# A change to a kernel

A Trainium2 kernel in Tile for eight cores. Each change is traced through the code before it is run; then its result is given, and at the end why.

## The inputs

From the reference program:

~~~python
kernel_name = 'mk_adj_preln_d2_adj_r2_16781a'
_drawn_inputs = setup_float32
def setup_float32(seed: int=0):
    np.random.seed(seed)
    _w = jnp.asarray
    def _rec_inputs():
        import jax
        import jax.numpy as jnp
        _gk = jax.random.key(0)
        x = -0.0002928 + 1 * jax.random.normal(jax.random.fold_in(_gk, 1), (4096, 256), jnp.float32)
        _a = jax.random.bernoulli(jax.random.fold_in(_gk, 2), 0.000976562, (4096, 4096))
        _af = _a.astype(jnp.float32)
        adj = _af
        return (x, adj)
    x, adj = _rec_inputs()
    def _L0_gnn_setup():
        import jax, jax.numpy as jnp
        import numpy as np
        N = 4096
        D_IN = 256
        D_OUT = 256
        NEG_BIG = -9000000000000000.0
        key = jax.random.key(0)
        kx, ka, kw, kb, kn, ke = jax.random.split(key, 6)
        x = jax.random.normal(kx, (N, D_IN), dtype=jnp.float32)
        adj = (jax.random.uniform(ka, (N, N)) > 0.9).astype(jnp.float32)
        stdv = 1.0 / np.sqrt(D_OUT)
        weight = jax.random.uniform(kw, (D_IN, D_OUT), minval=-stdv, maxval=stdv, dtype=jnp.float32)
        bias = jax.random.uniform(kb, (D_OUT,), minval=-stdv, maxval=stdv, dtype=jnp.float32)
        node_w = jax.random.uniform(kn, (D_IN, 1), minval=-1.0, maxval=1.0, dtype=jnp.float32)
        stdv_e = 1.0 / np.sqrt(D_IN)
        edge_w = jax.random.uniform(ke, (D_IN, D_IN), minval=-stdv_e, maxval=stdv_e, dtype=jnp.float32)
        return {'x': x, 'adj': adj, 'weight': weight, 'bias': bias, 'node_w': node_w, 'edge_w': edge_w}
    _L0_gnn_all = _L0_gnn_setup()
    _L0_gnn_in = {k: v for k, v in _L0_gnn_all.items() if k in ('weight', 'bias', 'node_w', 'edge_w')}
    del _L0_gnn_all
    def _L1_gnn_setup():
        import jax, jax.numpy as jnp
        import numpy as np
        N = 4096
        DIN = 256
        DOUT = 256
        key = jax.random.key(0)
        k1, k2, k3 = jax.random.split(key, 3)
        H_in = jax.random.normal(k1, (N, DIN), dtype=jnp.float32)
        u = jax.random.uniform(k2, (N, N), dtype=jnp.float32)
        upper = (u < 0.005).astype(jnp.float32)
        upper = jnp.triu(upper, k=1)
        A = upper + upper.T
        limit = np.sqrt(6.0 / (DIN + DOUT)).astype(np.float32)
        W = jax.random.uniform(k3, (DIN, DOUT), dtype=jnp.float32, minval=-limit, maxval=limit)
        return {'H_in': H_in, 'A': A, 'W': W}
    _L1_gnn_all = _L1_gnn_setup()
    _L1_gnn_in = {k: v for k, v in _L1_gnn_all.items() if k in ('W',)}
    del _L1_gnn_all
    return {'x': x, 'adj': adj, 'L0_gnn_weight': _L0_gnn_in['weight'], 'L0_gnn_bias': _L0_gnn_in['bias'], 'L0_gnn_node_w': _L0_gnn_in['node_w'], 'L0_gnn_edge_w': _L0_gnn_in['edge_w'], 'L1_gnn_W': _L1_gnn_in['W']}
def setup_float32(seed=0):
    import zlib
    import numpy as np
    out = dict(_drawn_inputs(seed))
    spreads = {}
    factors = {'L0_gnn_weight': 8.0, 'L0_gnn_node_w': 8.0, 'L0_gnn_edge_w': 8.0}
    for name, (base, spread) in spreads.items():
        noise = np.random.default_rng([zlib.crc32(name.encode()), seed]).standard_normal(out[name].shape)
        drawn = base * np.exp(spread * noise) if base else spread * noise
        out[name] = jnp.asarray(drawn.astype(out[name].dtype))
    for name, factor in factors.items():
        out[name] = (out[name] * factor).astype(out[name].dtype)
    return out
def setup_inputs():
    return {k: jnp.asarray(v).astype(jnp.bfloat16) for k, v in setup_float32(0).items()}
~~~

## The kernel

This version passes the check below.

~~~python
from contextlib import ExitStack
import concourse.bass as bass
from concourse import mybir
from concourse import masks
F32 = mybir.dt.float32
BF = mybir.dt.bfloat16
ALU = mybir.AluOpType
ACT = mybir.ActivationFunctionType
AX = mybir.AxisListType
RG = [list(range(8))]
NEG = -9000000000000000.0
EPS = 1e-5
R8 = ("core_a", "core_b", "hbm")
def input_shard_spec():
    return {"adj": (R8, None), "x": (R8, None)}
def kernel(tc, ins, outs):
    with ExitStack() as es:
        _body(tc, ins, outs, es)
def _body(tc, ins, outs, es):
    nc = tc.nc
    adj, x = ins["adj"], ins["x"]
    W0, B0 = ins["L0_gnn_weight"], ins["L0_gnn_bias"]
    NW, EW, W1 = ins["L0_gnn_node_w"], ins["L0_gnn_edge_w"], ins["L1_gnn_W"]
    out = outs[0]
    V, S, T, G, SP = nc.vector, nc.scalar, nc.tensor, nc.gpsimd, nc.sync
    sb = es.enter_context(tc.sbuf_pool(name="sb", bufs=1))
    wk = es.enter_context(tc.sbuf_pool(name="wk", bufs=2))
    pse = es.enter_context(tc.psum_pool(name="pe", bufs=2))
    pst = es.enter_context(tc.psum_pool(name="pt", bufs=2))
    pso = es.enter_context(tc.psum_pool(name="po", bufs=1))
    psm = es.enter_context(tc.psum_pool(name="pm", bufs=1))
    es.enter_context(tc.manual_schedule())
    def sync_after(late, early, why):
        tc.add_manual_dep(late.ins, early.ins.name,
                          mybir.DependencyInfo(mybir.DependencyClass.Sync, mybir.DependencyReason.DATA), reason=why)
    xs = sb.tile([128, 4, 256], BF, name="xs")
    xv = x[:, :].rearrange("(t p) d -> p t d", p=128)
    SP.dma_start(out=xs[:, 0:1, :], in_=xv[:, 0:1, :])
    SP.dma_start(out=xs[:, 1:4, :], in_=xv[:, 1:4, :])
    ew = sb.tile([128, 2, 256], BF, name="ew")
    SP.dma_start(out=ew[:], in_=EW[:, :].rearrange("(a p) d -> p a d", p=128))
    adjn = [sb.tile([128, 4096], BF, name=f"adjn{t}") for t in range(4)]
    SP.dma_start(out=adjn[0][:], in_=adj[0:128, :])
    nwb = sb.tile([128, 256], BF, name="nwb")
    bb = sb.tile([128, 256], BF, name="bb")
    w0 = sb.tile([128, 2, 256], BF, name="w0")
    w1 = sb.tile([128, 2, 256], BF, name="w1")
    SP.dma_start(out=nwb[:], in_=NW[:, 0:1].rearrange("d o -> o d").broadcast_to([128, 256]))
    nc.scalar.preload_act_table_set("natural_log_exp_and_others")
    ident = sb.tile([128, 128], BF, name="ident")
    masks.make_identity(nc, ident[:])
    identf = sb.tile([128, 128], F32, name="identf")
    V.tensor_copy(identf[:], ident[:])
    onesf = sb.tile([128, 128], F32, name="onesf")
    V.memset(onesf[:], 1.0)
    epst = sb.tile([128, 1], F32, name="epst")
    V.memset(epst[:], EPS)
    hT = [sb.tile([128, 8, 256], BF, name=f"hT{t}", tag=f"hT{t}") for t in range(4)]
    hN = [sb.tile([128, 8, 256], BF, name=f"hN{t}") for t in range(4)]
    la = sb.tile([128, 8, 4], F32, name="la")
    lg = sb.tile([128, 4], F32, name="lg")
    mv1 = sb.tile([128, 4, 2], F32, name="mv1")
    r1 = sb.tile([128, 4], F32, name="r1")
    b1 = sb.tile([128, 4], F32, name="b1")
    hb = sb.tile([128, 4, 256], BF, name="hb")
    hn = sb.tile([128, 4, 256], BF, name="hn")
    hTo = sb.tile([128, 4, 256], BF, name="hTo")
    qT = sb.tile([128, 2, 512], BF, name="qT")
    mm = sb.tile([128, 2, 256], BF, name="mm")
    et = sb.tile([128, 2, 256], BF, name="et")
    def stats(t):
        st = wk.tile([128, 6], F32, name="st")
        V.bn_stats(st[:], xs[:, t, :])
        V.bn_aggr(mv1[:, t, :], st[:])
    def rstd(a, b):
        S.activation(r1[:, a:b], mv1[:, a:b, 1], ACT.Ln, bias=epst[:])
        S.activation(r1[:, a:b], r1[:, a:b], ACT.Exp, scale=-0.5)
    def norm(t):
        V.scalar_tensor_tensor(b1[:, t:t + 1], mv1[:, t, 0:1], -1.0, r1[:, t:t + 1], ALU.mult, ALU.mult)
        V.tensor_scalar(hn[:, t, :], xs[:, t, :], r1[:, t:t + 1], b1[:, t:t + 1], ALU.mult, ALU.add)
    tps = {}
    def transp(t):
        tps[t] = pst.tile([128, 2, 128], BF, name="tp", tag="pt")
        for kh in range(2):
            T.transpose(tps[t][:, kh, :], hn[:, t, kh * 128:(kh + 1) * 128], ident[:])
    def evac_h(t):
        return V.tensor_scalar(hTo[:, t, :], tps[t][:].rearrange("p a b -> p (a b)"), 0.0, None, ALU.max)
    def relu_h(t):
        V.tensor_scalar(hb[:, t, :], hn[:, t, :], 0.0, None, ALU.max)
    def q_mm(a, b):
        qp = pse.tile([128, 2, 512], F32, name="qp", tag="e")
        n = (b - a) * 128
        for k2 in range(2):
            for kh in range(2):
                T.matmul(qp[:, k2, :n], lhsT=mm[:, kh, k2 * 128:(k2 + 1) * 128],
                         rhs=hTo[:, a:b, kh * 128:(kh + 1) * 128], start=(kh == 0), stop=(kh == 1))
        V.tensor_copy(qT[:, :, a * 128:b * 128], qp[:, :, :n])
    cc0 = tc.collective(replica_groups=RG, shared_outs=[d[:] for d in hT + hN] + [la[:]], sems=9)
    cc = cc0.__enter__()
    waits = []
    def send(c, dst, src, sem):
        waits.append((dst, sem, c.remote_dma_broadcast_einops(dst[:], src, remote_sem=sem, repeat="R p f -> S p R f")))
    def settle(c):
        for dst, sem, inc in waits:
            c.wait_inc(sem, inc, acquire=[dst[:]])
        waits.clear()
    stats(0)
    rstd(0, 1)
    for t in range(1, 4):
        stats(t)
        if t == 1:
            norm(0)
            transp(0)
    rstd(1, 4)
    evac_h(0)
    send(cc, hT[0], hTo[:, 0, :], cc.sems[0])
    norm(1)
    transp(1)
    norm(2)
    transp(2)
    evac_h(1)
    send(cc, hT[1], hTo[:, 1, :], cc.sems[1])
    norm(3)
    evac_h(2)
    transp(3)
    send(cc, hT[2], hTo[:, 2, :], cc.sems[2])
    ev3 = evac_h(3)
    send(cc, hT[3], hTo[:, 3, :], cc.sems[3])
    etp = pst.tile([128, 2, 2, 128], BF, name="etp", tag="pt")
    for kh in range(2):
        for nh in range(2):
            T.transpose(etp[:, nh, kh, :], ew[:, kh, nh * 128:(nh + 1) * 128], ident[:])
    S.copy(et[:], etp[:].rearrange("p a b c -> p a (b c)"))
    mp = pse.tile([128, 2, 256], F32, name="mp", tag="e")
    for kh in range(2):
        for nh in range(2):
            T.matmul(mp[:, kh, :], lhsT=et[:, nh, kh * 128:(kh + 1) * 128], rhs=et[:, nh, :], start=(nh == 0), stop=(nh == 1))
    S.copy(mm[:], mp[:])
    for t in range(4):
        relu_h(t)
        send(cc, hN[t], hb[:, t, :], cc.sems[4 + t])
    q_mm(0, 4)
    for a, src in ((1, adj[128:256, :]),):
        sync_after(SP.dma_start(out=adjn[a][:], in_=src), ev3, "adj1 behind hT")
    for t in range(4):
        hf = wk.tile([128, 256], F32, name="hf")
        S.activation(hf[:], xs[:, t, :], ACT.Relu, bias=b1[:, t:t + 1], scale=r1[:, t:t + 1])
        jk = wk.tile([128, 256], F32, name="jk")
        V.tensor_tensor_reduce(jk[:], hf[:], nwb[:], 1.0, 0.0, ALU.mult, ALU.add, lg[:, t:t + 1])
    send(cc, la, lg[:], cc.sems[8])
    settle(cc)
    cc0.__exit__(None, None, None)
    SP.dma_start(out=bb[:], in_=B0[:].rearrange("(o d) -> o d", o=1).broadcast_to([128, 256]))
    SP.dma_start(out=w0[:], in_=W0[:, :].rearrange("(a p) d -> p a d", p=128))
    SP.dma_start(out=w1[:], in_=W1[:, :].rearrange("(a p) d -> p a d", p=128))
    adjT = sb.tile([128, 32, 512], BF, name="adjT")
    x1 = sb.tile([128, 4, 256], F32, name="x1")
    gb = sb.tile([128, 4, 256], BF, name="gb")
    dinv = sb.tile([128, 4], F32, name="dinv")
    deg4 = sb.tile([128, 4, 4], F32, name="deg4")
    deg1 = sb.tile([128, 4], F32, name="deg1")
    na = sb.tile([128, 4], F32, name="na")
    gA = [sb.tile([128, 8, 256], BF, name=f"gA{t}") for t in range(4)]
    ngm = sb.tile([128, 1], F32, name="ngm")
    cms = [sb.tile([128, 4], F32, name=f"cm{t}") for t in range(4)]
    nmxs = [sb.tile([128, 1], F32, name=f"nmx{t}") for t in range(4)]
    pss = [sb.tile([128, 4], F32, name=f"ps{t}") for t in range(4)]
    scs = [sb.tile([128, 1], F32, name=f"sc{t}") for t in range(4)]
    xbs = [sb.tile([128, 256], F32, name=f"xb{t}") for t in range(4)]
    def pview(ap, c):
        return ap.rearrange("p (r t q) -> p t r q", r=8, t=4)[:, c]
    def r8(ap):
        return ap.rearrange("p (r q) -> p r q", r=8)
    nms, eps_, ems, pbs, pts, ptts, ops, ups = {}, {}, {}, {}, {}, {}, {}, {}
    def NM(n):
        t, c = divmod(n, 4)
        nms[n] = wk.tile([128, 1024], BF, name="nm", bufs=2)
        V.tensor_scalar(r8(nms[n][:]), pview(adjn[t][:], c), 0.0, NEG, ALU.is_le, ALU.mult)
    def E(n):
        t, c = divmod(n, 4)
        ep = eps_[n] = pse.tile([128, 2, 512], F32, name="ep", tag="e")
        for hh in range(2):
            for kh in range(2):
                T.matmul(ep[:, hh, :], lhsT=qT[:, kh, t * 128:(t + 1) * 128],
                         rhs=hT[c][:, 4 * hh:4 * hh + 4, kh * 128:(kh + 1) * 128], start=(kh == 0), stop=(kh == 1))
    def MSK(n):
        t, c = divmod(n, 4)
        ems[n] = wk.tile([128, 1024], F32, name="em", bufs=6)
        V.tensor_tensor_reduce(ems[n][:], eps_[n][:].rearrange("p a b -> p (a b)"), nms[n][:],
                               1.0, -3.0e38, ALU.add, ALU.max, cms[t][:, c:c + 1])
        if c == 3:
            V.tensor_reduce(nmxs[t][:], cms[t][:], axis=AX.X, op=ALU.max, negate=True)
    def EXP(n):
        t, c = divmod(n, 4)
        pbs[n] = wk.tile([128, 1024], BF, name="pb", bufs=4)
        S.activation(pbs[n][:], ems[n][:], ACT.Exp, bias=nmxs[t][:], accum_out=pss[t][:, c:c + 1])
    def MUL(n):
        t, c = divmod(n, 4)
        (G if c == 3 else V).tensor_tensor(r8(pbs[n][:]), r8(pbs[n][:]), pview(adjn[t][:], c), ALU.mult)
    def PT(n):
        pts[n] = pst.tile([128, 8, 128], BF, name="ptp", tag="pt")
        for r in range(8):
            T.transpose(pts[n][:, r, :], pbs[n][:, r * 128:(r + 1) * 128], ident[:])
    def EV(n, eng):
        ptts[n] = wk.tile([128, 8, 128], BF, name="ptt", bufs=3)
        if eng == 0:
            S.copy(ptts[n][:], pts[n][:])
        else:
            V.tensor_copy(ptts[n][:], pts[n][:])
    def PV(n):
        t, c = divmod(n, 4)
        if c == 0:
            ops[t] = pso.tile([128, 2, 128], F32, name="op")
        for dh in range(2):
            for r in range(8):
                T.matmul(ops[t][:, dh, :], lhsT=hN[c][:, r, dh * 128:(dh + 1) * 128], rhs=ptts[n][:, r, :],
                         start=(c == 0 and r == 0 and dh == 0), stop=(c == 3 and r == 7 and dh == 1))
    def DEG(n):
        t, c = divmod(n, 4)
        dj = wk.tile([128, 1024], BF, name="dj", bufs=1)
        S.activation(dj[:], adjn[t][:, c * 1024:(c + 1) * 1024], ACT.Copy, accum_out=deg4[:, t, c:c + 1])
    def SC(t):
        V.reduce_sum(scs[t][:], pss[t][:], axis=AX.X)
        V.reciprocal(scs[t][:], scs[t][:])
        V.tensor_scalar(scs[t][:], scs[t][:], na[:, t:t + 1], None, ALU.mult)
        V.reduce_sum(deg1[:, t:t + 1], deg4[:, t, :], axis=AX.X)
        V.tensor_scalar(deg1[:, t:t + 1], deg1[:, t:t + 1], 1.0, None, ALU.add)
    def XB(t):
        G.tensor_tensor(xbs[t][:], xs[:, t, :], bb[:], ALU.add)
    ots, mvs, r2s, b2s = {}, {}, {}, {}
    def OEV(t):
        ots[t] = wk.tile([128, 2, 128], BF, name="ot")
        V.tensor_copy(ots[t][:], ops[t][:])
    def U(t):
        ups[t] = psm.tile([128, 256], F32, name="up", tag="pm")
        for dh in range(2):
            T.matmul(ups[t][:], lhsT=ots[t][:, dh, :], rhs=w0[:, dh, :], start=(dh == 0), stop=(dh == 1))
    def X1(t):
        V.scalar_tensor_tensor(x1[:, t, :], ups[t][:], scs[t][:], xbs[t][:], ALU.mult, ALU.add)
        st = wk.tile([128, 6], F32, name="st")
        mvs[t] = wk.tile([128, 2], F32, name="mv2")
        V.bn_stats(st[:], x1[:, t, :])
        V.bn_aggr(mvs[t][:], st[:])
        r2s[t] = wk.tile([128, 1], F32, name="r2")
        V.tensor_scalar(r2s[t][:], mvs[t][:, 1:2], EPS, deg1[:, t:t + 1], ALU.add, ALU.mult)
    def LNR(t):
        S.activation(r2s[t][:], r2s[t][:], ACT.Ln)
        S.activation(r2s[t][:], r2s[t][:], ACT.Exp, scale=-0.5)
    def B2(t):
        b2s[t] = wk.tile([128, 1], F32, name="b2")
        V.scalar_tensor_tensor(b2s[t][:], mvs[t][:, 0:1], -1.0, r2s[t][:], ALU.mult, ALU.mult)
    def GR(t):
        S.activation(gb[:, t, :], x1[:, t, :], ACT.Relu, bias=b2s[t][:], scale=r2s[t][:])
    for n in range(4):
        NM(n)
        E(n)
        MSK(n)
        DEG(n)
    NM(4)
    E(4)
    MSK(4)
    NM(5)
    EXP(0)
    MUL(0)
    for t in range(4):
        XB(t)
    for a in (2, 3):
        d = SP.dma_start(out=adjn[a][:], in_=adj[128 * a:128 * a + 128, :])
    for c in range(4):
        SP.dma_start_transpose(out=adjT[:, c * 8:(c + 1) * 8, :], in_=adj[:, c * 1024:(c + 1) * 1024])
    ccg0 = tc.collective(replica_groups=RG, shared_outs=[g[:] for g in gA], sems=4)
    ccg = ccg0.__enter__()
    def NODE0():
        lmx = sb.tile([128, 1], F32, name="lmx")
        V.reduce_max(lmx[:], la[:], axis=AX.XY)
        sm = psm.tile([128, 128], F32, name="smt", tag="pm")
        T.transpose(sm[:1, :], lmx[:], identf[:])
        gm = sb.tile([1, 1], F32, name="gm")
        V.reduce_max(gm[:], sm[:1, :], axis=AX.X)
        smb = psm.tile([128, 1], F32, name="smb", tag="pm")
        T.matmul(smb[:], lhsT=onesf[:1, :], rhs=gm[:], start=True, stop=True)
        V.tensor_scalar(ngm[:], smb[:], -1.0, None, ALU.mult)
    def NODE1():
        le = sb.tile([128, 32], F32, name="le")
        ls = sb.tile([128, 1], F32, name="ls")
        S.activation(le[:], la[:].rearrange("p a b -> p (a b)"), ACT.Exp, bias=ngm[:], accum_out=ls[:])
        S.activation(na[:], lg[:], ACT.Exp, bias=ngm[:])
        ssb = psm.tile([128, 1], F32, name="ssb", tag="pm")
        T.matmul(ssb[:], lhsT=onesf[:], rhs=ls[:], start=True, stop=True)
        rs = sb.tile([128, 1], F32, name="rs")
        V.reciprocal(rs[:], ssb[:])
        V.tensor_scalar(na[:], na[:], rs[:], None, ALU.mult)
    yq = []
    fills = [(t, q, dh, r) for t in range(3) for q in range(4) for dh in range(2) for r in range(8)]
    def l1mm(t, q, dh, r, stop=False):
        T.matmul(yq[q][:, dh, :], lhsT=gA[t][:, r, dh * 128:(dh + 1) * 128], rhs=adjT[:, 4 * r + t, q * 128:(q + 1) * 128],
                 start=(t == 0 and r == 0 and dh == 0), stop=stop)
    def L1(k, lim=3):
        if not yq:
            for i in range(2):
                y = pse.tile([128, 2, 512], F32, name="yp", tag="e")
                yq.extend(y[:, j, 0:256].rearrange("p (a b) -> p a b", a=2) for j in range(2))
        for _ in range(k):
            if not fills or fills[0][0] > lim:
                return
            l1mm(*fills.pop(0))
    def L1own(t):
        for dh in range(2):
            T.matmul(yq[t][:, dh, :], lhsT=gb[:, t, dh * 128:(dh + 1) * 128], rhs=ident[:], start=False, stop=False)
    for n in range(17):
        s, c = divmod(n, 4)
        if n + 5 < 16:
            E(n + 5)
        if n == 2:
            NODE0()
        if n == 3:
            NODE1()
        if n >= 5 and c == 1:
            U(s - 1)
        if n < 16:
            PT(n)
        if n >= 1:
            PV(n - 1)
        if n >= 11:
            L1(16, 0 if n < 14 else 1)
        if c == 2 and s >= 1:
            LNR(s - 1)
        if n + 1 < 16:
            EXP(n + 1)
        if n + 5 < 16:
            MSK(n + 5)
        if c == 0 and s >= 1:
            SC(s - 1)
        if c == 1 and s >= 1:
            pass
        if n + 6 < 16:
            NM(n + 6)
        if n + 1 < 16:
            MUL(n + 1)
        if c == 2 and s >= 1:
            B2(s - 1)
            GR(s - 1)
            send(ccg, gA[s - 1], gb[:, s - 1, :], ccg.sems[s - 1])
            settle(ccg)
        if 4 <= n + 4 < 16:
            DEG(n + 4)
        if n < 16:
            EV(n, 0 if c in (0, 2) and n < 12 else 1)
        if c == 0 and s >= 1:
            OEV(s - 1)
        if c == 1 and s >= 1:
            X1(s - 1)
    U(3)
    X1(3)
    LNR(3)
    B2(3)
    GR(3)
    send(ccg, gA[3], gb[:, 3, :], ccg.sems[3])
    settle(ccg)
    ccg0.__exit__(None, None, None)
    S.activation(dinv[:], deg1[:], ACT.Ln)
    S.activation(dinv[:], dinv[:], ACT.Exp, scale=-0.5)
    L1(1000)
    for t in range(4):
        L1own(t)
    ob = sb.tile([128, 4, 256], BF, name="ob")
    oA = [sb.tile([128, 8, 256], BF, name=f"oA{t}", tag=f"hT{t}") for t in range(4)]
    cco0 = tc.collective(replica_groups=RG, shared_outs=[o[:] for o in oA], sems=4)
    cco = cco0.__enter__()
    ov = out[:, :].rearrange("(r t p) d -> t p r d", r=8, p=128)
    def fin(q):
        yt = wk.tile([128, 2, 128], BF, name="yt")
        V.tensor_copy(yt[:], yq[q])
        zp = psm.tile([128, 256], F32, name="zp", tag="pm")
        for dh in range(2):
            T.matmul(zp[:], lhsT=yt[:, dh, :], rhs=w1[:, dh, :], start=(dh == 0), stop=(dh == 1))
        z = wk.tile([128, 256], F32, name="z")
        S.activation(z[:], zp[:], ACT.Relu, scale=dinv[:, q:q + 1])
        V.tensor_tensor(ob[:, q, :], z[:], x1[:, q, :], ALU.add)
        send(cco, oA[q], ob[:, q, :], cco.sems[q])
        settle(cco)
        SP.dma_start(out=ov[q], in_=oA[q][:])
    def last(q):
        for dh in range(2):
            for r in range(8):
                l1mm(3, q, dh, r, stop=(dh == 1 and r == 7))
    last(0)
    for q in range(4):
        if q < 3:
            last(q + 1)
        fin(q)
    cco0.__exit__(None, None, None)
~~~

## The check

Each version is built for the chip and then run in the instruction-level simulator with its race detector on. The run must end, and the outputs must be finite and agree with the reference within bounds. A version can fail by a data race, a semaphore race, a deadlock, NaN or inf, wrong values, a read of memory that it has not written, or a refusal by the build. The simulator fills memory that was never written with NaN and refuses most reads of bytes that still belong to an earlier tile. Tile gives a tile its slot at its first write; tiles of one tag take their slots in the order in which the code first writes them, while other ready work may be reordered; a deadlock over slots is found when the kernel is built.

## Change 1, to the kernel above

~~~diff
--- before.py
+++ after.py
@@ -36,9 +36,10 @@
     xs = sb.tile([128, 4, 256], BF, name="xs")
     xv = x[:, :].rearrange("(t p) d -> p t d", p=128)
     SP.dma_start(out=xs[:, 0:1, :], in_=xv[:, 0:1, :])
-    SP.dma_start(out=xs[:, 1:4, :], in_=xv[:, 1:4, :])
     ew = sb.tile([128, 2, 256], BF, name="ew")
+    SP.dma_start(out=xs[:, 1:2, :], in_=xv[:, 1:2, :])
     SP.dma_start(out=ew[:], in_=EW[:, :].rearrange("(a p) d -> p a d", p=128))
+    SP.dma_start(out=xs[:, 2:4, :], in_=xv[:, 2:4, :])
     adjn = [sb.tile([128, 4096], BF, name=f"adjn{t}") for t in range(4)]
     SP.dma_start(out=adjn[0][:], in_=adj[0:128, :])
     nwb = sb.tile([128, 256], BF, name="nwb")
@@ -68,10 +69,12 @@
     qT = sb.tile([128, 2, 512], BF, name="qT")
     mm = sb.tile([128, 2, 256], BF, name="mm")
     et = sb.tile([128, 2, 256], BF, name="et")
+    sts = {}
     def stats(t):
-        st = wk.tile([128, 6], F32, name="st")
-        V.bn_stats(st[:], xs[:, t, :])
-        V.bn_aggr(mv1[:, t, :], st[:])
+        sts[t] = wk.tile([128, 6], F32, name="st")
+        V.bn_stats(sts[t][:], xs[:, t, :])
+    def aggr(t):
+        V.bn_aggr(mv1[:, t, :], sts[t][:])
     def rstd(a, b):
         S.activation(r1[:, a:b], mv1[:, a:b, 1], ACT.Ln, bias=epst[:])
         S.activation(r1[:, a:b], r1[:, a:b], ACT.Exp, scale=-0.5)
@@ -86,7 +89,8 @@
     def evac_h(t):
         return V.tensor_scalar(hTo[:, t, :], tps[t][:].rearrange("p a b -> p (a b)"), 0.0, None, ALU.max)
     def relu_h(t):
-        V.tensor_scalar(hb[:, t, :], hn[:, t, :], 0.0, None, ALU.max)
+        S.activation(hb[:, t, :], xs[:, t, :], ACT.Relu, bias=b1[:, t:t + 1], scale=r1[:, t:t + 1])
+    qps = {}
     def q_mm(a, b):
         qp = pse.tile([128, 2, 512], F32, name="qp", tag="e")
         n = (b - a) * 128
@@ -94,7 +98,9 @@
             for kh in range(2):
                 T.matmul(qp[:, k2, :n], lhsT=mm[:, kh, k2 * 128:(k2 + 1) * 128],
                          rhs=hTo[:, a:b, kh * 128:(kh + 1) * 128], start=(kh == 0), stop=(kh == 1))
-        V.tensor_copy(qT[:, :, a * 128:b * 128], qp[:, :, :n])
+        qps[a] = qp
+    def q_ev(a, b):
+        V.tensor_copy(qT[:, :, a * 128:b * 128], qps[a][:, :, :(b - a) * 128])
     cc0 = tc.collective(replica_groups=RG, shared_outs=[d[:] for d in hT + hN] + [la[:]], sems=9)
     cc = cc0.__enter__()
     waits = []
@@ -105,27 +111,17 @@
             c.wait_inc(sem, inc, acquire=[dst[:]])
         waits.clear()
     stats(0)
+    aggr(0)
     rstd(0, 1)
-    for t in range(1, 4):
-        stats(t)
-        if t == 1:
-            norm(0)
-            transp(0)
-    rstd(1, 4)
+    stats(1)
+    norm(0)
+    transp(0)
+    aggr(1)
+    rstd(1, 2)
+    stats(2)
+    aggr(2)
     evac_h(0)
     send(cc, hT[0], hTo[:, 0, :], cc.sems[0])
-    norm(1)
-    transp(1)
-    norm(2)
-    transp(2)
-    evac_h(1)
-    send(cc, hT[1], hTo[:, 1, :], cc.sems[1])
-    norm(3)
-    evac_h(2)
-    transp(3)
-    send(cc, hT[2], hTo[:, 2, :], cc.sems[2])
-    ev3 = evac_h(3)
-    send(cc, hT[3], hTo[:, 3, :], cc.sems[3])
     etp = pst.tile([128, 2, 2, 128], BF, name="etp", tag="pt")
     for kh in range(2):
         for nh in range(2):
@@ -135,24 +131,33 @@
     for kh in range(2):
         for nh in range(2):
             T.matmul(mp[:, kh, :], lhsT=et[:, nh, kh * 128:(kh + 1) * 128], rhs=et[:, nh, :], start=(nh == 0), stop=(nh == 1))
+    norm(1)
+    transp(1)
+    stats(3)
+    aggr(3)
+    rstd(2, 4)
     S.copy(mm[:], mp[:])
+    evac_h(1)
+    send(cc, hT[1], hTo[:, 1, :], cc.sems[1])
+    norm(2)
+    transp(2)
+    q_mm(0, 1)
+    norm(3)
+    evac_h(2)
+    transp(3)
+    send(cc, hT[2], hTo[:, 2, :], cc.sems[2])
+    q_ev(0, 1)
+    evac_h(3)
+    send(cc, hT[3], hTo[:, 3, :], cc.sems[3])
+    q_mm(1, 4)
     for t in range(4):
         relu_h(t)
         send(cc, hN[t], hb[:, t, :], cc.sems[4 + t])
-    q_mm(0, 4)
-    for a, src in ((1, adj[128:256, :]),):
-        sync_after(SP.dma_start(out=adjn[a][:], in_=src), ev3, "adj1 behind hT")
-    for t in range(4):
+    def LOGIT(t):
         hf = wk.tile([128, 256], F32, name="hf")
         S.activation(hf[:], xs[:, t, :], ACT.Relu, bias=b1[:, t:t + 1], scale=r1[:, t:t + 1])
         jk = wk.tile([128, 256], F32, name="jk")
         V.tensor_tensor_reduce(jk[:], hf[:], nwb[:], 1.0, 0.0, ALU.mult, ALU.add, lg[:, t:t + 1])
-    send(cc, la, lg[:], cc.sems[8])
-    settle(cc)
-    cc0.__exit__(None, None, None)
-    SP.dma_start(out=bb[:], in_=B0[:].rearrange("(o d) -> o d", o=1).broadcast_to([128, 256]))
-    SP.dma_start(out=w0[:], in_=W0[:, :].rearrange("(a p) d -> p a d", p=128))
-    SP.dma_start(out=w1[:], in_=W1[:, :].rearrange("(a p) d -> p a d", p=128))
     adjT = sb.tile([128, 32, 512], BF, name="adjT")
     x1 = sb.tile([128, 4, 256], F32, name="x1")
     gb = sb.tile([128, 4, 256], BF, name="gb")
@@ -176,12 +181,13 @@
         t, c = divmod(n, 4)
         nms[n] = wk.tile([128, 1024], BF, name="nm", bufs=2)
         V.tensor_scalar(r8(nms[n][:]), pview(adjn[t][:], c), 0.0, NEG, ALU.is_le, ALU.mult)
+    last_e = {}
     def E(n):
         t, c = divmod(n, 4)
         ep = eps_[n] = pse.tile([128, 2, 512], F32, name="ep", tag="e")
         for hh in range(2):
             for kh in range(2):
-                T.matmul(ep[:, hh, :], lhsT=qT[:, kh, t * 128:(t + 1) * 128],
+                last_e[n] = T.matmul(ep[:, hh, :], lhsT=qT[:, kh, t * 128:(t + 1) * 128],
                          rhs=hT[c][:, 4 * hh:4 * hh + 4, kh * 128:(kh + 1) * 128], start=(kh == 0), stop=(kh == 1))
     def MSK(n):
         t, c = divmod(n, 4)
@@ -251,25 +257,39 @@
         V.scalar_tensor_tensor(b2s[t][:], mvs[t][:, 0:1], -1.0, r2s[t][:], ALU.mult, ALU.mult)
     def GR(t):
         S.activation(gb[:, t, :], x1[:, t, :], ACT.Relu, bias=b2s[t][:], scale=r2s[t][:])
-    for n in range(4):
+    NM(0)
+    E(0)
+    MSK(0)
+    q_ev(1, 4)
+    for n in range(1, 4):
         NM(n)
         E(n)
         MSK(n)
-        DEG(n)
+        DEG(n - 1)
+        if n == 1:
+            d1 = SP.dma_start(out=adjn[1][:], in_=adj[128:256, :])
+            sync_after(d1, last_e[1], "adj1 behind hT")
+    for t in range(4):
+        LOGIT(t)
+    EXP(0)
+    DEG(3)
     NM(4)
     E(4)
     MSK(4)
+    m0 = MUL(0)
+    d2 = SP.dma_start(out=adjn[2][:], in_=adj[256:384, :])
+    sync_after(d2, last_e[4], "adj2 behind hN0")
     NM(5)
-    EXP(0)
-    MUL(0)
-    for t in range(4):
-        XB(t)
-    for a in (2, 3):
-        d = SP.dma_start(out=adjn[a][:], in_=adj[128 * a:128 * a + 128, :])
-    for c in range(4):
+    send(cc, la, lg[:], cc.sems[8])
+    settle(cc)
+    cc0.__exit__(None, None, None)
+    SP.dma_start_transpose(out=adjT[:, 0:8, :], in_=adj[:, 0:1024])
+    SP.dma_start(out=bb[:], in_=B0[:].rearrange("(o d) -> o d", o=1).broadcast_to([128, 256]))
+    SP.dma_start(out=w0[:], in_=W0[:, :].rearrange("(a p) d -> p a d", p=128))
+    SP.dma_start(out=adjn[3][:], in_=adj[384:512, :])
+    SP.dma_start(out=w1[:], in_=W1[:, :].rearrange("(a p) d -> p a d", p=128))
+    for c in range(1, 4):
         SP.dma_start_transpose(out=adjT[:, c * 8:(c + 1) * 8, :], in_=adj[:, c * 1024:(c + 1) * 1024])
-    ccg0 = tc.collective(replica_groups=RG, shared_outs=[g[:] for g in gA], sems=4)
-    ccg = ccg0.__enter__()
     def NODE0():
         lmx = sb.tile([128, 1], F32, name="lmx")
         V.reduce_max(lmx[:], la[:], axis=AX.XY)
@@ -307,7 +327,18 @@
     def L1own(t):
         for dh in range(2):
             T.matmul(yq[t][:, dh, :], lhsT=gb[:, t, dh * 128:(dh + 1) * 128], rhs=ident[:], start=False, stop=False)
+    ccg0 = ccg = None
+    def sendg(t):
+        send(ccg, gA[t], gb[:, t, :], ccg.sems[t])
+        settle(ccg)
     for n in range(17):
+        if n == 4:
+            for t in range(4):
+                XB(t)
+        if n == 7:
+            ccg0 = tc.collective(replica_groups=RG, shared_outs=[g[:] for g in gA], sems=4)
+            ccg = ccg0.__enter__()
+            sendg(0)
         s, c = divmod(n, 4)
         if n + 5 < 16:
             E(n + 5)
@@ -340,8 +371,8 @@
         if c == 2 and s >= 1:
             B2(s - 1)
             GR(s - 1)
-            send(ccg, gA[s - 1], gb[:, s - 1, :], ccg.sems[s - 1])
-            settle(ccg)
+            if n > 7:
+                sendg(s - 1)
         if 4 <= n + 4 < 16:
             DEG(n + 4)
         if n < 16:
~~~

### Trace

1. Hunks in order.
- Loads: `xs` is split into tiles 0, 1, 2:4, with `ew` between them on SP.
- `stats` is split into `stats`/`aggr`, with tag `st` (2 slots) kept in `sts`.
- `relu_h` moves to ScalarE and reads `xs`, `b1`, `r1`.
- `q_mm` is split into `q_mm`/`q_ev`; `qps` holds PSUM tag `e` (2 slots of 2 banks).
- The prologue is reordered: `etp` (tag `pt`) now sits between `transp(0)` and `transp(1)`, and `q_mm` is called as (0,1) and (1,4).
- The logits become `LOGIT(t)`. The `la` send, `settle(cc)`, the exit of `cc0`, and the `bb`/`w0`/`w1` loads leave their old place.
- `E` records `last_e[n]`.
- The score prologue is rewritten: E(0..4), `q_ev(1,4)`, DEG(n-1), the `adjn[1]` and `adjn[2]` loads with manual deps, LOGIT, EXP(0), MUL(0), NM(5). The `la` send, `settle(cc)` and the exit follow all of these.
- `ccg0` opens at n == 7 with `sendg(0)`; later sends go through `sendg`. XB moves to n == 4.

2. Loads. `xs[:, 0:1]`, `xs[:, 1:2]` and `xs[:, 2:4]` cover tiles 0 to 3 with nothing missing. `stats(2)` and `stats(3)` read what the third load writes. Closed.

3. `st` slots. The order is stats(0), aggr(0), stats(1), aggr(1), stats(2), aggr(2), stats(3), aggr(3). Tile 2 reuses slot 0 after `V.bn_aggr(mv1[:, t, :], sts[t][:])` for t=0. `rstd(1, 2)` follows aggr(1), and `rstd(2, 4)` follows aggr(3). All four `r1` columns are written before their `norm`. Closed.

4. `relu_h` on ScalarE: do `b1` and `r1` exist by then? The loop comes after `norm(3)`, and `norm` writes `b1[:, t:t + 1]`. The scale and bias are [128,1] SBUF operands, which the Trainium skill's ScalarE page allows. The result is relu(x*r1+b1) rounded once to bf16 instead of through `hn`, a difference of rounding only. Closed.

5. Tag `pt`, two slots: tp0 takes slot 0, etp slot 1, tp1 slot 0 after `evac_h(0)`, tp2 slot 1 after `S.copy(et...)`, and tp3 slot 0 after `evac_h(1)`.
Can the engine queues cross?
- TensorE order: transp(0), etp, mp, transp(1), transp(2), q_mm(0,1), transp(3), q_mm(1,4).
- ScalarE order: rstd(0,1), rstd(1,2), et copy, rstd(2,4), mm copy.
- VectorE order: evac_h(0), norm(1), stats(3), aggr(3), evac_h(1), norm(2), norm(3), evac_h(2), q_ev(0,1), evac_h(3).

transp(2) needs norm(2), which needs rstd(2,4), which needs aggr(3); aggr(3) needs only a load. mp needs et. q_mm(0,1) needs the mm copy, which waits on mp, earlier on TensorE. There is no cycle.

6. Tag `e`, two slots: mp slot 0, qp(0) slot 1, qp(1) slot 0 after the mm copy, E(0) slot 1 after `q_ev(0, 1)`, E(1) slot 1 after MSK(0), E(2) slot 0 after `q_ev(1, 4)`. VectorE runs NM(0), MSK(0), q_ev(1,4), and TensorE issues q_mm(1,4) before E(0). MSK(0) waits on E(0), which needs only `q_ev(0, 1)` for its slot. No cycle.
E(0) to E(3) use `qT` columns 0:128 from q_ev(0,1). E(4) uses 128:256, from `qps[1][:, :, :384]` into 128:512. Each q_mm group fills one bank per k2. Closed.

7. `E` also reads `hT[c]`: `rhs=hT[c][:, 4 * hh:4 * hh + 4, ...]`. Who fills those bytes, and what makes E wait? The filler is `c.remote_dma_broadcast_einops(dst[:], src, remote_sem=sem, repeat="R p f -> S p R f")`, in which all eight cores write slices of each core's `hT[t]`. Slices 1 to 7 of a core's tile come from other cores' DMAs and are announced on `cc.sems[t]`. The only wait on these semaphores is in `settle`: `c.wait_inc(sem, inc, acquire=[dst[:]])`. `send` itself only appends to `waits`.

8. Where does `settle(cc)` now stand? In the old text it came directly after the `la` send and before the first `E`. In the new text the sequence is: eight sends of `hT` and `hN`; E(0), E(1), E(2), E(3), LOGIT, EXP(0), E(4), MUL(0), NM(5), `send(cc, la, ...)`, and only then `settle(cc)`. No other `settle(cc)` appears among the added lines. At E(0), `waits` holds eight unserved entries (sems 0 to 7). E(0) therefore reads all eight rank slices of `hT[0]` before any `wait_inc` on `cc.sems[0]`. E(1) to E(3) do the same for `hT[1..3]`, and E(4) for `hT[0]` again.

9. Could another line order them? E(0) depends on `q_ev(0, 1)` and, through the slot, on local `qp`; both are local. Even if the local send were taken as a write of `hT[0]`, its completion covers this core's outgoing data, not seven other cores' arrivals. `sync_after(d1, last_e[1], "adj1 behind hT")` orders the load after E(1), not E(1) after the arrival. It presumes that E waits for `hT`, but nothing printed makes it. An acquire placed after the reads can order only accesses that follow it. The suspicion stands: TensorE reads and remote DMA writes of `hT[0..3]` are unordered. The Trainium skill's overview page says engines run in parallel and synchronize only through semaphores, and the DMA page says data has landed only at the full semaphore count.

10. How it shows. The remote writes meet E's reads on the same SBUF bytes with no semaphore between, which is what a race detector reports. On a schedule where E(0) runs before arrival, it also reads bytes never written, so a read of memory that it has not written is a companion symptom. Whether the builder refuses a read ahead of the acquire is not shown.

11. `hN` and `la`: `PV(0)` is at n=1 and `NODE0` at n=2, both after `settle(cc)`. Closed by its place ahead of the loop.

12. The SP queue: `d1` waits for E(1), `d2` for E(4). E(4) needs MSK(2), which uses `adjn[0]`; MSK(4) needs NM(4), hence `d1`. Nothing E(1) needs sits behind `d1` on SP. No cycle.

13. Remaining moves. DEG covers 0 to 2 in the loop, then DEG(3), then 4 to 15 by n+4. GR(0) runs at n=6 and `sendg(0)` at n=7; `sendg(1)` is at n=10 and `sendg(2)` at n=14. `L1` starts at n=11 on `gA[0]`, after its settle. XB at n=4 precedes X1(0) at n=5. `m0` is None and unused. Closed.

14. Weighing. Slots, queues and values hold. The one fault is that E(0) to E(4) read `hT` ahead of the only wait on `cc.sems[0..3]`, and it is present on every schedule. The forecast is a data race between remote DMA writes and TensorE reads; a never-written read is the nearest alternative report.

Verdict before the run: it fails with a data race (chance of passing: 6 in 100).

### Result

The version failed with a data race.

~~~text
concourse.bass_interp.WorkerRaceCondition: Worker process crashed during simulation: 1 (exit code 1), 5 (exit code 1), 6 (exit code 1), 7 (exit code 1)
Worker 1 raised bass_rust.RaceCondition: Multi-core race on hT0_142: prior op issued by core 0, current op issued by core 0 (detected on core 0)
READ(hT0_142) without proper synchronization with prior op WRITE(hT0_142) that updates collective_0_88 to 2, but this READ only waited on collective_0_88 >= 0.
Prior Instruction I-183 :  PL RemoteDMABroadcastHostgenTriggerAnt wait:S[monotonic_255]>=R[Pool_monotonic_255_cnt] out=[dt.bfloat16@hT0_142_set:[[2048, 128], [1, 2048]]] in=[dt.bfloat16@hTo_157_set:[[1024, 128], [1, 256]]] contiguous_bytes=512 remote_sem=101 remote_sem_name=collective_0_88 local_sem_update=SyncUpdate(sync_type='semaphore', id=121, ant_name='DMAHOSTGEN1_88', update_mode='sem-add-imm', update_value=16, update_reg=None) src_stride_d=0 src_stride_i=262144 src_stride_j=0 dst_stride_s=512 dst_stride_i=262144 dst_stride_j=0 dim_i=128 dim_j=1 dst_shared=False cce=0 cce_dtype=0 replica [cut]
Current Instruction I-276 :  PE Matmult wait:S[DMAHOSTGEN1_88]>=16 out=[dt.float32@ep_275_set:[[1024, 128], [1, 512]]] in=[dt.bfloat16@hT0_142_set:[[2048, 128], [256, 4], [1, 128]], dt.bfloat16@qT_158_set:[[1024, 128], [1, 128]]] start_tensor_calc=True stop_tensor_calc=False tile_size=(128, 128) tile_position=(0, 0) ldweights=False  layer=timed_kernel
Prior Instruction Traceback:
File "kernel.py", line 18, in kernel
_body(tc, ins, outs, es)
File "kernel.py", line 124, in _body
send(cc, hT[0], hTo[:, 0, :], cc.sems[0])
File "kernel.py", line 108, in send
waits.append((dst, sem, c.remote_dma_broadcast_einops(dst[:], src, remote_sem=sem, repeat="R p f -> S p R f")))
~~~

## Trying a fix

Step 8 found it: I-276, a matmul of E, reads hT0_142 having waited on collective_0_88 >= 0, while I-183, the send of hT[0], raises that semaphore to 2. The eight announcements must precede E(0); a settle(cc) after the hN sends supplies them, for hT[1] to hT[3] too.

~~~diff
--- before.py
+++ after.py
@@ -154,4 +154,5 @@
         relu_h(t)
         send(cc, hN[t], hb[:, t, :], cc.sems[4 + t])
+    settle(cc)
     def LOGIT(t):
         hf = wk.tile([128, 256], F32, name="hf")
~~~

E(0) to E(4) now follow the acquires of hT[0] to hT[3]. By default a wait_inc executes nothing, so no engine is held, and all eight sends stand before E(0) without needing it. The remaining risk is a fault this race hid; the orders checked show none. Chance of passing: 88 in 100.

The patched version passed the check.

The run confirms that one `settle(cc)` ahead of `E(0)`, which declares all eight counts, closes the race, and it shows no fault behind it in the simulator; the patched version was not run on a chip. The patch cures the fault and gives up no part of the change. "The eight announcements must precede E(0)" is too strong: only that of `hT[0]` must. Those of `hT[1]` to `hT[3]` are due before E(1) to E(3), and those of `hN` before the `PV` that read them.

## Why change 1 failed

The deciding rule, a settled fact about the tools, is that `wait_inc` by default executes nothing and, of this core's accesses to the acquired buffers, orders only the later ones. Before the change, `settle(cc)` stood ahead of every `E`, so each one waited for its tile.

On a chip this does harm. I-276 reads four rank slices, at least three written by peers, and the wait shown for it covers only the local send; the overview skill page says engines synchronize only through semaphores. Stale scores could result (not run).

The trace in hindsight. The forecast was right. Step 8 decided it, and step 9 rightly found nothing else that orders the peers' arrivals.

Two details are false. Step 7 says "Slices 1 to 7 of a core's tile come from other cores' DMAs". That holds for rank 0 only; on rank r, the seven slices other than r are foreign. Step 1 says that after `sendg(0)` the later sends go through `sendg`; the last one, of `gA[3]` after the loop, is still a plain `send` and `settle(ccg)`. Neither touches the verdict.

Step 10's companion symptom did not show in the printed message, and its doubt whether the builder refuses the early read is settled: the program was built and simulated. The patched version also bears out steps 5, 6 and 12 for the simulator, since those slots and queues are unchanged there.

To carry over. When a change moves a `settle` or `wait_inc` later, or a read of an acquired buffer earlier, list every read that needs the arrived data and check that none now stands ahead of the declaration, because an acquire orders only later accesses.
